# A change to a kernel

A Trainium2 kernel in raw Bass. Each change is traced through the code before it is run; then its result is given, and at the end why.

## The inputs

The reference program's inputs, by name, type and shape:

~~~text
x: float32 [50000, 128]
src: int32 [50000]
dst: int32 [50000]
edge_attr_70: float32 [50000, 70]
edge_weight: float32 [50000]
L0_gnn_W_self0: float32 [128, 128]
L0_gnn_W_neigh0: float32 [128, 128]
L0_gnn_b0: float32 [128]
L0_gnn_W_self1: float32 [128, 128]
L0_gnn_W_neigh1: float32 [128, 128]
L0_gnn_b1: float32 [128]
L1_gnn_Wf: float32 [449, 128]
L1_gnn_bf: float32 [128]
L1_gnn_Wq: float32 [128, 128]
L1_gnn_Wk: float32 [128, 128]
L1_gnn_Wa: float32 [128, 1]
L1_gnn_Wu: float32 [128, 128]
L1_gnn_bu: float32 [128]
L2_gnn_W: float32 [128, 128]
L2_gnn_b: float32 [128]
L2_gnn_bn_gamma: float32 [128]
L2_gnn_bn_beta: float32 [128]
L2_gnn_ln_gamma: float32 [128]
L2_gnn_ln_beta: float32 [128]
L3_gnn_W: float32 [3, 128, 128]
L3_gnn_b: float32 [3, 128]
~~~

## The kernel

This version passes the check below. Parts that the changes do not touch are left out, as marked.

~~~python
from contextlib import ExitStack
import concourse.bass as bass
from concourse import mybir
F32 = mybir.dt.float32
BF16 = mybir.dt.bfloat16
F16 = mybir.dt.float16
I32 = mybir.dt.int32
ALU = mybir.AluOpType
ACT = mybir.ActivationFunctionType
AX = mybir.AxisListType
P = 128
N_REAL = 50000
D = 128
TILES = 392
NP = TILES * P
STEPS = 2 * TILES
# ... lines 17 to 24 stand in the diff
EF = 65
ZW = 130
EPS = 1e-5
WARM = 16
CHUNKS = [(c * P, min(P, TILES - c * P)) for c in range((TILES + P - 1) // P)]
class Signal:
    def __init__(self, handle, base=WARM):
        self.sem, self.base = handle, base
    def at(self, n):
        return n + self.base
    def advance(self, n):
        self.base += n
class Chain:
    def __init__(self, signal, eng, rounds=0, per_round=0):
        self.counter, self.eng, self.start, self.n = signal, eng, rounds * per_round, 0
    def mark(self, ins):
        ins.then_inc(self.counter.sem, 1)
        self.n += 1
        return self.counter.at(self.start + self.n)
    def wait(self, value=None):
        self.eng.wait_ge(self.counter.sem, self.counter.at(self.start + self.n) if value is None else value)
class Signals:
    def __init__(self, make):
        self.all = []
        def sig(name):
            self.all.append(make(name))
# ... lines 51 to 56 stand in the diff
        self.in_t = sig("in_t")
        self.in_copied = sig("in_copied")
        self.mm_done = sig("mm_done")
        self.mm_read = sig("mm_read")
        self.mm2_done = sig("mm2_done")
        self.out_ready = sig("out_ready")
        self.x_ready = sig("x_ready")
        self.h_ready = sig("h_ready")
# ... lines 65 to 84 left out
def setup(k, ctx):
    nc = k.nc
    def sb(name, shape, dt=F32):
        return ctx.enter_context(nc.sbuf_tensor(name, shape, dt))
    def sig(name, base=WARM):
        return Signal(ctx.enter_context(nc.semaphore(name)), base)
    def dram(name, shape, dt=F32):
        return nc.dram_tensor(name, shape, dt, kind="Internal").ap()
    k.ps = ctx.enter_context(nc.psum_tensor("ps", [P, 8, 512], F32))
    k.ident = sb("ident", [P, P])
    k.iota = sb("iota", [P, P])
    k.w = {n: sb("w_" + n, [P, P]) for n in
           ("self0", "neigh0", "self1", "neigh1", "ni", "nj", "ea", "q", "k", "u", "gcn", "g0", "g1", "g2")}
    k.wf_diff = sb("wf_diff", [P, P])
    k.wa = sb("w_a", [P, 1])
    k.bf = sb("b_f", [P, 1])
    k.b = {n: sb("b_" + n, [P, GT, D]) for n in
# ... lines 102 to 123 stand in the diff
    k.rec = {"dst": dram("rec_dst", [NP, 4]), "src": dram("rec_src", [NP, 2])}
# ... lines 125 to 130 stand in the diff
    k.s = Signals(sig)
    k.norm_signals = [[sig(f"{name}{n}") for n in range(2)] for name in
                      ("bn_ready", "stat_ready", "root_ready", "inverse_ready", "factors_ready")]
    return k
def constants_and_loads(k, ins):
    nc, s = k.nc, k.s
    wf = ins["L1_gnn_Wf"]
    loads = [(k.w["self0"][:, :], ins["L0_gnn_W_self0"]), (k.w["neigh0"][:, :], ins["L0_gnn_W_neigh0"]),
# ... lines 139 to 143 left out
             (k.w["g0"][:, :], ins["L3_gnn_W"][0]), (k.w["g1"][:, :], ins["L3_gnn_W"][1]),
             (k.w["g2"][:, :], ins["L3_gnn_W"][2]), (k.wa[:, :], ins["L1_gnn_Wa"]),
             (k.bf[:, :], ins["L1_gnn_bf"].rearrange("(d a) -> d a", a=1)),
             (k.bn_rows[:, 0, :], ins["L2_gnn_bn_gamma"].rearrange("(a d) -> a d", a=1)),
             (k.bn_rows[:, 1, :], ins["L2_gnn_bn_beta"].rearrange("(a d) -> a d", a=1))]
    biases = {"b0": ins["L0_gnn_b0"], "b1": ins["L0_gnn_b1"], "u": ins["L1_gnn_bu"], "gcn": ins["L2_gnn_b"],
              "ln_g": ins["L2_gnn_ln_gamma"], "ln_b": ins["L2_gnn_ln_beta"],
# ... lines 151 to 156 stand in the diff
        made = ctx.enter_context(nc.semaphore("consts_made"))
# ... lines 158 to 169 stand in the diff
            pool.iota(diff_i[:, :], pattern=[[1, P]], base=0, channel_multiplier=-1).then_inc(made, 1)
            for n in range(8):
                pool.dma_start(k.z[n * P:(n + 1) * P, 0:D], ins["x"][0:P, :]).then_inc(k.pool_dma[n].sem, 16)
                k.pool_dma[n].base = 16
            for n in range(8):
                pool.wait_ge(k.pool_dma[n].sem, 16)
            both = [signal for pair in k.norm_signals for signal in pair]
            for signal in k.s.all + both + [k.dve_chain]:
                pool.sem_inc(signal.sem, WARM)
        @block.vector
        def _(dve):
            dve.wait_ge(made, 2)
            dve.tensor_copy(k.iota[:, :], lane_i[:, :])
# ... lines 183 to 189 stand in the diff
            dve.tensor_tensor(k.w["ni"][:, :], k.w["ni"][:, :], k.wf_diff[:, :], ALU.add)
            dve.tensor_tensor(k.w["nj"][:, :], k.w["nj"][:, :], k.wf_diff[:, :], ALU.subtract)
def prepare(k, ins):
    with ExitStack() as ctx:
        starts = {o: ctx.enter_context(k.nc.sbuf_tensor("starts_" + o, [P, TILES + 1], F32))
                  for o in ("src", "dst")}
        order_edges(k, ins, starts)
        for n, o in enumerate(("src", "dst")):
            plan_steps(k, n, o, starts[o])
def order_edges(k, ins, starts):
    nc, s = k.nc, k.s
    keys = ("src", "dst")
    with ExitStack() as ctx:
        def sb(name, shape, dt=F32):
            return ctx.enter_context(nc.sbuf_tensor(name, shape, dt))
        def sem(name):
            return ctx.enter_context(nc.semaphore(name))
# ... lines 207 to 220 left out
        before = sb("before", [P, P], BF16)
# ... lines 222 to 224 left out
        onehot = sb("onehot_tile", [P, 2, 2, TILES], BF16)
        lane_hot = sb("lane_hot", [P, 2, 4, P], BF16)
        products = sb("products", [P, 2, GT, TILES], BF16)
        rec = {"dst": sb("recs_dst", [P, TILES, 4]), "src": sb("recs_src", [P, TILES, 2])}
# ... lines 229 to 233 left out
        staged = {"dst": sb("staged_dst", [P, 2, GT, 4]), "src": sb("staged_src", [P, 2, GT, 2])}
        iotas, loaded, prepared = sem("iotas"), sem("loaded"), sem("prepared")
        above_ready, counted, starts_read = sem("above_ready"), sem("counted"), sem("starts_read")
# ... lines 237 to 239 left out
        with nc.Block() as block:
            @block.sync
            def _(sp):
                sp.dma_start(k.edge_src[:, :], ins["src"].rearrange("(p t) -> p t", p=P)).then_inc(loaded, 16)
                sp.dma_start(k.edge_dst[:, :], ins["dst"].rearrange("(p t) -> p t", p=P)).then_inc(loaded, 16)
                sp.dma_start(ew[:, :], ins["edge_weight"].rearrange("(p t) -> p t", p=P)).then_inc(loaded, 16)
                sp.wait_ge(loaded, 48)
            @block.gpsimd
            def _(pool):
                pool.iota(bins_i[:, :], pattern=[[1, TILES + 1]], base=0, channel_multiplier=0).then_inc(iotas, 1)
                pool.iota(tri_i[:, :], pattern=[[1, P]], base=0, channel_multiplier=-1).then_inc(iotas, 1)
                pool.iota(edge_i[:, :], pattern=[[1, TILES]], base=0, channel_multiplier=TILES).then_inc(iotas, 1)
            @block.vector
            def _(dve):
# ... lines 254 to 260 left out
                dve.tensor_copy(rec["src"][:, :, 1], edge_i[:, :])
# ... lines 262 to 265 left out
                dve.tensor_scalar(lane_i[:, :], node_i["dst"][:, :], 127, None, ALU.bitwise_and)
                dve.tensor_copy(rec["src"][:, :, 0], node_i["src"][:, :])
                dve.tensor_copy(rec["dst"][:, :, 0], node_i["dst"][:, :])
                dve.tensor_copy(rec["dst"][:, :, 1], node_i["src"][:, :])
                c.mark(dve.tensor_copy(rec["dst"][:, :, 2], ew[:, :]))
                c.mark(dve.tensor_copy(part_b[:, :], ew[:, :]))
                c.wait()
# ... lines 273 to 276 left out
                c.wait()
                c.mark(dve.tensor_tensor(rest[0][:, :], ew[:, :], ew_part[0][:, :], ALU.subtract))
                c.wait()
                c.mark(dve.tensor_copy(part_b[:, :], rest[0][:, :]))
                c.wait()
                c.mark(dve.tensor_copy(ew_part[1][:, :], part_b[:, :]))
                c.wait()
                c.mark(dve.tensor_tensor(rest[1][:, :], rest[0][:, :], ew_part[1][:, :], ALU.subtract))
                c.wait()
                c.mark(dve.tensor_copy(part_b[:, :], rest[1][:, :]))
                c.wait()
                ins_ = c.mark(dve.tensor_copy(ew_part[2][:, :], part_b[:, :]))
                c.wait()
                dve.sem_inc(prepared, 1)
                k.dve_chain.advance(c.n)
        with nc.Block() as block:
            @block.vector
            def _(dve):
                with dve.Fori(0, TILES // 2) as it:
                    for n in range(4):
                        o, t = keys[n % 2], it * 2 + n // 2
                        dve.wait_ge(s.step_done.sem, s.step_done.at(it * 4 + n - 3))
                        dve.tensor_scalar(above[:, n, :], bins[:, :], tile_f[o][:, bass.ds(t, 1)], None,
                                          ALU.is_gt).then_inc(s.onehot_ready.sem, 1)
                for n, o in enumerate(keys):
                    dve.wait_ge(s.step_done.sem, s.step_done.at(2 * TILES))
                    dve.tensor_copy(starts[o][:, :], count_ps[o])
            @block.tensor
            def _(pe):
                def count(it, n, first):
                    pe.wait_ge(s.onehot_ready.sem, s.onehot_ready.at(it * 4 + n + 1))
                    pe.matmul(count_ps[keys[n % 2]], ones[:, :], above[:, n, :], start=first, stop=True,
                              skip_group_check=True).then_inc(s.step_done.sem, 1)
                for n in range(4):
                    count(0, n, n < 2)
                with pe.Fori(1, TILES // 2) as it:
                    for n in range(4):
                        count(it, n, False)
# ... lines 315 to 318 left out
        with nc.Block() as block:
            @block.vector
            def _(dve):
# ... lines 322 to 365 left out
                c.wait()
# ... lines 367 to 372 left out
            def _(act):
                act.wait_ge(k.dve_chain.sem, k.dve_end)
                act.activation(k.dinv_w[:, :], k.dinv_w[:, :], ACT.Sqrt)
                act.activation(k.dinv_c[:, :], k.dinv_c[:, :], ACT.Sqrt)
            @block.tensor
            def _(pe):
# ... lines 379 to 399 left out
            def _(pool):
                with pool.Fori(0, GROUPS // 2) as it:
                    for half in range(2):
                        g = it * 2 + half
                        pool.wait_ge(k.dve_chain.sem, k.dve_chain.at(g * 6 + 6))
                        pool.sem_inc(k.pool_pass, 1)
                        for n, o in enumerate(keys):
                            for q in range(GT):
                                pool.indirect_dma_start(
                                    k.rec[o], bass.IndirectOffsetOnAxis(ap=place[:, half, n, q:q + 1], axis=0),
                                    staged[o][:, half, q, :], None).then_inc(k.pool_dma[half].sem, 16)
                for half in range(2):
                    pool.wait_ge(k.pool_dma[half].sem, k.pool_dma[half].at(128 * GROUPS // 2))
# ... lines 413 to 420 left out
def plan_steps(k, number, o, starts):
    nc, s = k.nc, k.s
    with ExitStack() as ctx:
        def sb(name, shape, dt=F32):
            return ctx.enter_context(nc.sbuf_tensor(f"{name}_{o}", shape, dt))
        def sem(name):
            return ctx.enter_context(nc.semaphore(f"{name}_{o}"))
        width = 4 if o == "dst" else 2
        half = STEPS // 2
        recs = sb("sorted", [P, TILES, width])
# ... lines 431 to 442 left out
        ik = sb("ik", [P, STEPS])
        jk = sb("jk", [P, STEPS])
        jk128 = sb("jk128", [P, STEPS])
        row = sb("row", [1, 6, STEPS])
        row_i = sb("row_i", [1, 3, STEPS], I32)
        ls_row = sb("ls_row", [1, 512])
        trash_i = sb("trash_i", [1, STEPS], I32)
        loaded, iotas, ready, transposed, copied = (sem(n) for n in ("recs", "iotas_p", "chosen_r", "trans", "copied"))
        summed, last_ready, last_out, last_in = (sem(n) for n in ("summed", "last_r", "last_out", "last_in"))
        cols = k.rel[o]
        values = [recs[:, :, 0]] + ([recs[:, :, 2]] if o == "dst" else [])
        with nc.Block() as block:
            @block.sync
            def _(sp):
                sp.dma_start(recs[:, :, :], k.rec[o].rearrange("(p t) c -> p t c", p=P)).then_inc(loaded, 16)
                sp.wait_ge(last_ready, 1)
                for c in range(4):
                    sp.dma_start(k.last_step_dram[number, c * P:(c + 1) * P].rearrange("(p a) -> p a", a=1),
                                 last[:, 0, c:c + 1]).then_inc(last_out, 16)
                sp.wait_ge(last_out, 64)
                sp.dma_start(ls_row[:, :], k.last_step_dram[number:number + 1, :]).then_inc(last_in, 16)
                sp.wait_ge(last_in, 16)
                sp.wait_ge(loaded, 16)
            @block.gpsimd
            def _(pool):
# ... lines 468 to 474 stand in the diff
                c = Chain(k.dve_chain, dve)
                dve.wait_ge(iotas, 4)
                dve.tensor_copy(k_f[:, :], k_i[:, :])
# ... lines 478 to 483 stand in the diff
                c.wait()
                c.mark(dve.tensor_scalar(thr[:, 1, :], thr[:, 0, :], -float(P), None, ALU.add))
                c.wait()
                for a in range(2):
                    for n in range(4):
                        c.mark(dve.tensor_scalar(junk[:, :], starts[:, 1:TILES + 1], thr[:, a, n:n + 1], 0.0,
                                                 ALU.is_le, ALU.add, accum_out=last[:, a, n:n + 1]))
                        c.wait()
                c.mark(dve.tensor_tensor(last[:, 0, :], last[:, 0, :], index[:, :], ALU.add))
                c.mark(dve.scalar_tensor_tensor(last[:, 1, :], last[:, 1, :], -1.0, index[:, :], ALU.add, ALU.add))
                c.wait()
                dve.sem_inc(last_ready, 1)
                for n, (_, size) in enumerate(CHUNKS):
                    dve.tensor_scalar(gt[:, n, :], k_f[:, :], last[:, 0, n:n + 1], None, ALU.is_gt)
                    c.mark(dve.tensor_scalar(le[:, n, :], k_f[:, :], last[:, 0, n:n + 1], None, ALU.is_le))
                    c.wait()
                    c.mark(dve.scalar_tensor_tensor(chosen[:, n, :], k_f[:, :], last[:, 1, n:n + 1], le[:, n, :],
                                                    ALU.is_gt, ALU.mult))
                c.wait()
                dve.sem_inc(ready, 1)
                dve.wait_ge(transposed, len(values))
                for v in range(len(values)):
                    for n, (_, size) in enumerate(CHUNKS):
                        to = (node_t, w_t)[v]
                        c.mark(dve.tensor_copy(to[0:size, n, :], k.ps[0:size, v, n * P:(n + 1) * P]))
                c.wait()
                dve.sem_inc(copied, 1)
                dve.wait_ge(summed, 1)
                for h in range(2):
                    c.mark(dve.tensor_copy(ik[:, h * half:(h + 1) * half], k.ps[:, 2 + h, 0:half]))
# ... lines 514 to 520 stand in the diff
                c.mark(dve.tensor_copy(row[:, 2, :], trash_i[:, :]))
                c.wait()
                c.mark(dve.tensor_scalar(jk128[:, :], jk[:, :], float(P), None, ALU.mult))
                dve.tensor_tensor(row[:, 3, :], jk[0:1, :], row[:, 2, :], ALU.subtract)
                c.mark(dve.tensor_copy(row_i[:, 0, :], row[:, 1, :]))
                c.wait()
                for h in range(2):
                    cut = slice(h * half, (h + 1) * half)
                    dve.tensor_tensor(k.rel[o][:, cut], k.ps[:, 4 + h, 0:half], jk128[:, cut], ALU.subtract)
                    if o == "dst":
                        dve.tensor_copy(k.weight[:, cut], k.ps[:, 6 + h, 0:half])
                c.mark(dve.tensor_scalar(row_i[:, 2, :], row[:, 1, :], float(-(-65536 // SLOTS)), None, ALU.mult))
# ... lines 533 to 555 stand in the diff
                pe.wait_ge(loaded, 16)
                for v, value in enumerate(values):
                    for n, (first, size) in enumerate(CHUNKS):
                        mm = pe.transpose(k.ps[0:size, v, n * P:(n + 1) * P], value[:, first:first + size],
                                          k.ident[:, :])
                    mm.then_inc(transposed, 1)
                pe.wait_ge(ready, 1)
                pe.wait_ge(copied, 1)
                for h in range(2):
                    cut = slice(h * half, (h + 1) * half)
                    jobs = [(2, ones, gt), (4, node_t, chosen)] + ([(6, w_t, chosen)] if o == "dst" else [])
                    for bank, lhs, rhs in jobs:
                        for n, (_, size) in enumerate(CHUNKS):
                            l = ones[0:size, :] if lhs is ones else lhs[0:size, n, :]
# ... lines 570 to 664 stand in the diff
    def turn(it, r, groups=None):
        for p, part in enumerate(parts):
            g, slot, rnd = it * RING + (r - p), (r - p) % RING, it - (1 if r < p else 0)
            if groups is None or 0 <= g < groups:
                part(g, slot, rnd)
    for r in range(RING):
        turn(0, r, GROUPS)
# ... lines 672 to 676 left out
def node_pass(k, loads, stores, engines, tallies):
    nc, s = k.nc, k.s
    with nc.Block() as block:
        @block.sync
        def _(sp):
            def body(g, r, it):
                sp.wait_ge(k.pool_dma[r].sem, k.pool_dma[r].at(it * (16 * len(stores))))
                sp.sem_inc(k.sp_pass, 1)
                for buf, table, *cols in loads:
                    c = cols[0] if cols else D
                    sp.dma_start(buf[:, r, :, 0:c], rows(table, g * GT, GT)[:, :, 0:c]
                                 ).then_inc(k.sp_dma[r].sem, 16)
            by_groups(sp, body)
        @block.gpsimd
        def _(pool):
            def body(g, r, it):
                pool.wait_ge(s.out_ready.sem, s.out_ready.at(g + 1))
                pool.sem_inc(k.pool_pass, 1)
                for buf, table in stores:
                    pool.dma_start(rows(table, g * GT, GT), buf[:, r]).then_inc(k.pool_dma[r].sem, 16)
            by_groups(pool, body)
            for r in range(RING):
                pool.wait_ge(k.pool_dma[r].sem, k.pool_dma[r].at(16 * len(stores) * (GROUPS // RING)))
# ... lines 700 to 706 left out
    for signal, n in tallies:
# ... lines 708 to 710 left out
class Norm:
    def __init__(self, k, ctx, number=0):
        self.k = k
        self.bn, self.stat, self.root_sig, self.inverse, self.factor = (x[number] for x in k.norm_signals)
        def sb(name, shape):
            return ctx.enter_context(k.nc.sbuf_tensor(k.name(name), shape, F32))
        self.stats, self.mv = sb("bn_stats", [P, RING, GT, 6]), sb("mean_var", [P, RING, GT, 2])
        self.root, self.scale = sb("root", [P, RING, GT]), sb("rstd", [P, RING, GT])
        self.shift = sb("shift", [P, RING, GT])
    def statistics(self, dve, x, g, r):
# ... lines 721 to 723 left out
        dve.sem_inc(self.k.dve_pass, 1)
# ... lines 725 to 731 left out
    def factors(self, dve, g, r, extra=None):
        n = 2 if extra is not None else 1
        dve.wait_ge(self.root_sig.sem, self.root_sig.at(g + 1))
        dve.reciprocal(self.scale[:, r, :], self.root[:, r, :]).then_inc(self.inverse.sem, 1)
# ... lines 736 to 740 left out
        dve.scalar_tensor_tensor(self.shift[:, r, :], self.mv[:, r, :, 0], -1.0, self.scale[:, r, :],
                                 ALU.mult, ALU.mult).then_inc(self.factor.sem, 1)
    def apply(self, act, g, r, out, x, func):
        act.wait_ge(self.factor.sem, self.factor.at(g + 1))
        for q in range(GT):
            ins = act.activation(out[:, r, q, :], x[:, r, q, :], func, bias=self.shift[:, r, q:q + 1],
                                 scale=self.scale[:, r, q:q + 1])
# ... lines 748 to 751 left out
def ring_buffer(k, ctx, name, width=D):
    return ctx.enter_context(k.nc.sbuf_tensor(k.name(name), [P, RING, GT, width], F32))
def pair_buffer(k, ctx, name):
    return ctx.enter_context(k.nc.sbuf_tensor(k.name(name), [P, 2, GT, D], F32))
def bank(k, n):
    return k.ps[:, n, :].rearrange("p (t d) -> p t d", t=GT)
def norm_pass(k, x, out):
    s = k.s
    with ExitStack() as ctx:
        xb, hb = ring_buffer(k, ctx, "x"), ring_buffer(k, ctx, "h")
        norm = Norm(k, ctx)
        def vector(dve):
            def stats(g, r, it):
                dve.wait_ge(k.sp_dma[r].sem, k.sp_dma[r].at((it + 1) * 16))
# ... lines 766 to 776 left out
def sage_pass(k, h, w_self, w_neigh, bias, out, x=None, x_out=None):
    s = k.s
    with ExitStack() as ctx:
# ... lines 780 to 785 left out
        loads = [(hb, h), (ab, k.agg)] + ([(xb, x)] if x is not None else [])
# ... lines 787 to 789 left out
        def scalar(act):
            def copy(g, r, it):
                b = r % 2
                landed(act, r, it)
                act.wait_ge(s.h_t.sem, s.h_t.at(bank_free(g, r)))
                for q in range(GT):
                    ins = act.activation(mean[:, b, q, :], ab[:, r, q, :], ACT.Copy,
                                         scale=k.mean_scale[:, bass.ds(g * GT + q, 1)])
                ins.then_inc(s.part_ready.sem, 1)
                act.wait_ge(s.in_t.sem, s.in_t.at(g + 1))
                act.wait_ge(s.mm_done.sem, s.mm_done.at(bank_free(g, r)))
                act.copy(h_t[:, b], bank(k, b)).then_inc(s.in_copied.sem, 1)
# ... lines 802 to 811 left out
        def tensor(pe):
            def turn(g, r, it):
# ... lines 814 to 835 left out
        def vector(dve):
            def copy(g, r, it):
                b = r % 2
                dve.wait_ge(s.h_t.sem, s.h_t.at(g + 1))
                dve.wait_ge(s.mm_done.sem, s.mm_done.at(bank_free(g, r)))
                dve.tensor_copy(a_t[:, b], bank(k, 2 + b)).then_inc(s.h_copied.sem, 1)
            def add(g, r, it):
# ... lines 843 to 861 left out
def attention_pass(k, h, x, x_out, out):
    s = k.s
    with ExitStack() as ctx:
# ... lines 865 to 870 left out
        loads = [(hb, h), (ab, k.agg_src, D + 1), (xb, x)]
        def landed(eng, r, it):
            eng.wait_ge(k.sp_dma[r].sem, k.sp_dma[r].at((it + 1) * (16 * len(loads))))
        def scalar(act):
# ... lines 875 to 884 left out
            def scaled(g, r, it):
                act.wait_ge(s.mm2_done.sem, s.mm2_done.at(g + 1))
                for q in range(GT):
                    ins = act.activation(ob[:, r, q, :], bank(k, 6 + r % 2)[:, q, :], ACT.Copy,
                                         scale=k.dinv_w[:, bass.ds(g * GT + q, 1)])
                ins.then_inc(s.out_ready.sem, 1)
            by_groups(act, first, lambda g, r, it: None, normed, lambda g, r, it: None, scaled)
        def tensor(pe):
            def turn(g, r, it):
# ... lines 894 to 923 left out
        def vector(dve):
            def add(g, r, it):
# ... lines 926 to 943 left out
            def copy(g, r, it):
                b = r % 2
                dve.wait_ge(s.h_t.sem, s.h_t.at(g + 1))
                dve.wait_ge(s.mm2_done.sem, s.mm2_done.at(bank_free(g, r)))
                dve.tensor_copy(n_t[:, b], bank(k, 2 + b)).then_inc(s.h_copied.sem, 1)
# ... lines 949 to 953 left out
def elu_pass(k, table, out):
    s, nc = k.s, k.nc
    with ExitStack() as ctx:
# ... lines 957 to 960 left out
        def vector(dve):
            dve.memset(ones[:, :], 1.0).then_inc(ones_ready, 1)
            def first(g, r, it):
# ... lines 964 to 966 left out
                for q in range(GT):
                    ins = dve.scalar_tensor_tensor(tb[:, r, q, :], ab[:, r, q, :],
# ... lines 969 to 1015 left out
def batch_factors(k):
    nc = k.nc
    with ExitStack() as ctx:
        def sb(name, shape):
            return ctx.enter_context(nc.sbuf_tensor(name, shape, F32))
# ... lines 1021 to 1025 left out
        with nc.Block() as block:
            @block.vector
            def _(dve):
# ... lines 1029 to 1056 left out
            def _(act):
                act.wait_ge(var_ready, 1)
                act.activation(sq[:, :], sq[:, :], ACT.Sqrt, bias=k.eps[0:1, 0:1]).then_inc(root_ready, 1)
            @block.tensor
            def _(pe):
                pe.wait_ge(rows_ready, 1)
                pe.matmul(k.ps[:, 2, 0:2 * D], ones[:, :], factor[:, :, :].rearrange("p n d -> p (n d)"),
                          start=True, stop=True).then_inc(spread, 1)
def batch_pass(k, o, x, x_out, out):
    s = k.s
    with ExitStack() as ctx:
        eb, xb, yb, ob = (ring_buffer(k, ctx, n) for n in ("o", "x", "y", "out"))
        inner, outer = Norm(k, ctx, 0), Norm(k, ctx, 1)
        def vector(dve):
# ... lines 1071 to 1079 left out
            def add(g, r, it):
# ... lines 1081 to 1100 left out
def gcn_pass(k, table, w, bias, out, x=None):
    s = k.s
    with ExitStack() as ctx:
# ... lines 1104 to 1106 left out
        loads = [(ab, k.agg), (tb, table)] + ([(xb, x)] if x is not None else [])
        def landed(eng, r, it):
            eng.wait_ge(k.sp_dma[r].sem, k.sp_dma[r].at((it + 1) * (16 * len(loads))))
        def vector(dve):
            def add(g, r, it):
                landed(dve, r, it)
                dve.tensor_tensor(ab[:, r], ab[:, r], tb[:, r], ALU.add).then_inc(s.first_add.sem, 1)
            def finish(g, r, it):
                dve.wait_ge(s.mm_done.sem, s.mm_done.at(g + 1))
                for q in range(GT):
                    ins = dve.scalar_tensor_tensor(tb[:, r, q, :], bank(k, 4 + r % 2)[:, q, :],
# ... lines 1118 to 1125 left out
            def copy(g, r, it):
                act.wait_ge(s.in_t.sem, s.in_t.at(g + 1))
                act.wait_ge(s.mm_done.sem, s.mm_done.at(bank_free(g, r)))
                act.copy(sum_t[:, r % 2], bank(k, r % 2)).then_inc(s.in_copied.sem, 1)
# ... lines 1130 to 1159 left out
    scale = float(D) ** -0.5
    with ExitStack() as ctx:
        def sb(name, shape, dt=F32):
            return ctx.enter_context(nc.sbuf_tensor(name, shape, dt))
# ... lines 1164 to 1166 left out
        staged = sb("staged_ij", [P, 2, 2, GT], I32)
# ... lines 1168 to 1177 left out
        ps = k.ps
# ... lines 1179 to 1265 left out
                def stage(g, b, it):
                    act.wait_ge(k.pool_dma[b].sem, k.pool_dma[b].at(it * (16 * 2 * GT)))
                    act.copy(staged[:, b, 0, :], k.edge_src[:, bass.ds(g * GT, GT)])
                    act.copy(staged[:, b, 1, :], k.edge_dst[:, bass.ds(g * GT, GT)]
                             ).then_inc(s.idx_staged.sem, 1)
                def copy(g, b, it):
                    act.wait_ge(s.in_t.sem, s.in_t.at(g + 1))
                    act.copy(ni_t[:, b, :], ps[:, B_NI, :]).then_inc(s.in_copied.sem, 1)
                    act.copy(ea_t[0:EF, b, :], ps[0:EF, B_EA, :]).then_inc(s.in_copied.sem, 1)
# ... lines 1275 to 1295 left out
                def copy(g, b, it):
                    dve.wait_ge(s.in_t.sem, s.in_t.at(g + 1))
                    dve.tensor_copy(nj_t[:, b, :], ps[:, B_NJ, :]).then_inc(s.in_copied.sem, 1)
                    dve.wait_ge(k.sp_dma[b].sem, k.sp_dma[b].at((it + 1) * 16))
                    dve.tensor_scalar(mask[:, b, :], ea[:, b, :, 0], 8.0, None, ALU.is_lt
                                      ).then_inc(s.mask_ready.sem, 1)
# ... lines 1302 to 1337 left out
        for signal, n in ((s.in_t, 1), (s.in_copied, 3), (s.h_t, 1), (s.mm_done, 1), (s.k_ready, 1),
                          (s.g_ready, 1), (s.u_ready, 1), (s.idx_staged, 1), (s.q_ready, 1),
                          (s.exp_ready, 1), (s.a_ready, 2), (s.mask_ready, 1), (s.f_ready, 1),
                          (s.prod_ready, 1), (s.um_ready, 1), (s.z_ready, 1), (k.dve_chain, 2)):
# ... lines 1342 to 1345 left out
    def name(text):
        k.names += 1
        return f"{text}_{k.names}"
# ... lines 1349 to 1376 left out
        for n, step in enumerate(steps[:stop]):
# ... lines 1378 to 1384 left out
def kernel(**inputs):
# ... lines 1386 to 1390 left out
    for name in NAMES:
# ... lines 1392 to 1397 left out
        ins[name] = nc.dram_tensor(name, a.shape, mybir.dt.from_np(a.dtype), kind="ExternalInput").ap()
# ... lines 1399 to 1402 left out
~~~

## The check

Each version is built for the chip and then run in the instruction-level simulator with its race detector on. The run must end, and the outputs must be finite and agree with the reference within bounds. A version can fail by a data race, a semaphore race, a deadlock, NaN or inf, wrong values, a read of memory that it has not written, or a refusal by the build. The simulator fills memory that was never written with NaN and refuses most reads of bytes that still belong to an earlier tile. The race detector takes semaphore waits and drains, with what follows from them, as order. Queue order serves between TensorE's matmuls and transposes, except in the row-tile case below; on another engine it does not order a compute instruction's write after an earlier compute instruction's read, whatever the distance. It also counts as data races, when nothing orders them, two engines on one PSUM bank and 32-partition quadrant, reads included; two matmuls from different row tiles of one tiling mode into one bank and quadrant; and two Pool instructions in which different Q7 cores both read or both write the same 16 partitions, the cores being counted from each operand's start partition. A wait on an engine's compute instruction covers its earlier compute instructions. Most reads of SBUF or PSUM bytes last written under another tensor's name are refused, padding included.

## Change 1, to the kernel above

~~~diff
--- before.py
+++ after.py
@@ -17,8 +17,10 @@
 GT = 4
 GROUPS = TILES // GT
 RING = 7
-SPG = 8
-SGROUPS = STEPS // SPG
+SPARE = 8
+HALF = 4
+REGION = 8
+SPT = 16
 SLOTS = RING * GT
 LANDING = 2
 EA = 70
@@ -51,6 +53,7 @@
             return self.all[-1]
         self.tiles_ready = sig("tiles_ready")
         self.idx_staged = sig("idx_staged")
+        self.cols_staged = sig("cols_staged")
         self.onehot_ready = sig("onehot_ready")
         self.step_done = sig("step_done")
         self.acc_done = sig("acc_done")
@@ -102,22 +105,22 @@
            ("b0", "b1", "u", "gcn", "ln_g", "ln_b", "g0", "g1", "g2", "bn_a", "bn_b")}
     k.bn_rows = sb("bn_rows", [1, 2, D])
     k.eps = sb("eps", [P, 1])
-    k.rel = {o: sb("rel_" + o, [P, STEPS + GT]) for o in ("dst", "src")}
-    k.keep = {o: sb("keep_" + o, [P, STEPS]) for o in ("dst", "src")}
-    k.weight = sb("weight_dst", [P, STEPS + GT])
-    k.idx = {o: sb("idx_" + o, [P, TILES], I32) for o in ("dst", "src")}
+    k.rel = {o: sb("rel_" + o, [P, STEPS + SPT]) for o in ("dst", "src")}
+    k.keep = {o: sb("keep_" + o, [P, STEPS + SPT]) for o in ("dst", "src")}
+    k.weight = sb("weight_dst", [P, STEPS + SPT])
+    k.idx = {o: sb("idx_" + o, [P, TILES + SLOTS], I32) for o in ("dst", "src")}
     k.edge_src = sb("edge_src", [P, TILES], I32)
     k.edge_dst = sb("edge_dst", [P, TILES], I32)
     k.ctl_slot = {o: sb("ctl_slot_" + o, [1, STEPS], I32) for o in ("dst", "src")}
-    k.ctl_out = {o: sb("ctl_out_" + o, [1, STEPS], I32) for o in ("dst", "src")}
-    k.ctl_ready = {o: sb("ctl_ready_" + o, [1, SGROUPS], I32) for o in ("dst", "src")}
+    k.ctl_out = {o: sb("ctl_out_" + o, [1, 2, STEPS // 2], I32) for o in ("dst", "src")}
+    k.ctl_ready = {o: sb("ctl_ready_" + o, [1, STEPS // REGION], I32) for o in ("dst", "src")}
     k.ctl_free = {o: sb("ctl_free_" + o, [1, GROUPS], I32) for o in ("dst", "src")}
     k.mean_scale = sb("mean_scale", [P, TILES])
     k.dinv_w = sb("dinv_w", [P, TILES])
     k.dinv_c = sb("dinv_c", [P, TILES])
     k.table = [dram(f"table{n}", [NP, D]) for n in range(2)]
-    k.agg = dram("agg", [NP + SPG * P, D])
-    k.agg_src = dram("agg_src", [NP + SPG * P, ZW])
+    k.agg = dram("agg", [NP + SPARE * P, D])
+    k.agg_src = dram("agg_src", [NP + SPARE * P, ZW])
     k.z = dram("z", [NP, ZW])
     k.res = [dram(f"residual{n}", [NP, D]) for n in range(2)]
     k.elu_out = dram("elu_out", [NP, D])
@@ -125,6 +128,8 @@
     k.last_step_dram = dram("last_step", [2, 512])
     k.sp_dma = [sig(f"sp_dma{n}", 0) for n in range(8)]
     k.pool_dma = [sig(f"pool_dma{n}", 0) for n in range(8)]
+    k.sp_store = [sig(f"sp_store{n}", 0) for n in range(SPT // HALF)]
+    k.act_store = [sig(f"act_store{n}", 0) for n in range(SPT // HALF)]
     k.dve_chain = sig("dve_chain")
     k.pool_pass, k.dve_pass, k.sp_pass = (ctx.enter_context(nc.semaphore(n)) for n in
                                           ("pool_pass", "dve_pass", "sp_pass"))
@@ -151,6 +156,10 @@
               "g0": ins["L3_gnn_b"][0], "g1": ins["L3_gnn_b"][1], "g2": ins["L3_gnn_b"][2]}
     for name, b in biases.items():
         loads.append((k.b[name][:, 0, :], b.partition_broadcast(P)))
+    sp_loads = loads[len(k.act_store):]
+    sp_signals = k.sp_store + [k.sp_dma[n % 8] for n in range(len(sp_loads) - len(k.sp_store))]
+    for signal in k.act_store + sp_signals:
+        signal.advance(16)
     with ExitStack() as ctx:
         lane_i = ctx.enter_context(nc.sbuf_tensor("lane_i", [P, P], I32))
         diff_i = ctx.enter_context(nc.sbuf_tensor("diff_i", [P, P], I32))
@@ -158,12 +167,16 @@
         block = ctx.enter_context(nc.Block())
         @block.sync
         def _(sp):
-            for n, (to, of) in enumerate(loads):
-                sp.dma_start(to, of).then_inc(k.sp_dma[n % 8].sem, 16)
-            for n in range(8):
-                count = len(loads[n::8])
-                sp.wait_ge(k.sp_dma[n].sem, 16 * count)
-                k.sp_dma[n].base = 16 * count
+            for signal, (to, of) in zip(sp_signals, sp_loads):
+                sp.dma_start(to, of).then_inc(signal.sem, 16)
+            for signal in k.sp_store + k.sp_dma:
+                sp.wait_ge(signal.sem, signal.base)
+        @block.scalar
+        def _(act):
+            for signal, (to, of) in zip(k.act_store, loads):
+                act.dma_start(to, of).then_inc(signal.sem, 16)
+            for signal in k.act_store:
+                act.wait_ge(signal.sem, signal.base)
         @block.gpsimd
         def _(pool):
             pool.iota(lane_i[:, :], pattern=[[1, P]], base=0, channel_multiplier=0).then_inc(made, 1)
@@ -183,7 +196,9 @@
             dve.tensor_scalar(k.ident[:, :], diff_i[:, :], 0.0, None, ALU.is_equal)
             dve.memset(k.eps[:, :], EPS)
             for n in range(8):
-                dve.wait_ge(k.sp_dma[n].sem, 16 * len(loads[n::8]))
+                dve.wait_ge(k.sp_dma[n].sem, k.sp_dma[n].base)
+            for signal in k.sp_store + k.act_store:
+                dve.wait_ge(signal.sem, signal.base)
             for name in biases:
                 for t in range(1, GT):
                     dve.tensor_copy(k.b[name][:, t, :], k.b[name][:, 0, :])
@@ -468,7 +483,7 @@
                 pool.iota(k_i[:, :], pattern=[[1, STEPS]], base=0, channel_multiplier=0).then_inc(iotas, 1)
                 pool.iota(thr_i[:, :], pattern=[[P * P, 4]], base=P - 1, channel_multiplier=P).then_inc(iotas, 1)
                 pool.iota(index_i[:, :], pattern=[[P, 4]], base=0, channel_multiplier=1).then_inc(iotas, 1)
-                pool.iota(trash_i[:, :], pattern=[[0, STEPS // SPG], [1, SPG]], base=TILES,
+                pool.iota(trash_i[:, :], pattern=[[0, STEPS // SPARE], [1, SPARE]], base=TILES,
                           channel_multiplier=0).then_inc(iotas, 1)
             @block.vector
             def _(dve):
@@ -478,6 +493,8 @@
                 dve.tensor_copy(index[:, :], index_i[:, :])
                 dve.memset(ones[:, :], 1.0)
                 dve.memset(k.rel[o][:, STEPS:], -1.0)
+                dve.memset(k.keep[o][:, STEPS:], 0.0)
+                dve.memset(k.idx[o][:, TILES:], 0)
                 if o == "dst":
                     dve.memset(k.weight[:, STEPS:], 0.0)
                 c.mark(dve.tensor_copy(thr[:, 0, :], thr_i[:, :]))
@@ -514,7 +531,7 @@
                 c.wait()
                 c.mark(dve.tensor_tensor(jk[:, :], k_f[:, :], ik[:, :], ALU.subtract))
                 dve.memset(k.keep[o][:, 0:1], 0.0)
-                dve.tensor_tensor(k.keep[o][:, 1:], ik[:, 1:], ik[:, 0:STEPS - 1], ALU.not_equal)
+                dve.tensor_tensor(k.keep[o][:, 1:STEPS], ik[:, 1:], ik[:, 0:STEPS - 1], ALU.not_equal)
                 dve.memset(row[:, 0, STEPS - 1:STEPS], 1.0)
                 dve.tensor_tensor(row[:, 0, 0:STEPS - 1], ik[0:1, 1:], ik[0:1, 0:STEPS - 1], ALU.is_equal)
                 dve.tensor_scalar(row[:, 1, :], ik[0:1, :], float(TILES - 1), None, ALU.min)
@@ -533,23 +550,27 @@
                 c.wait()
                 c.mark(dve.tensor_scalar(row_i[:, 2, :], row_i[:, 2, :], 16, None, ALU.arith_shift_right))
                 c.wait()
-                dve.scalar_tensor_tensor(k.ctl_slot[o][:, :], row_i[:, 2, :], -float(SLOTS), row_i[:, 0, :],
-                                         ALU.mult, ALU.add)
+                c.mark(dve.scalar_tensor_tensor(row_i[:, 2, :], row_i[:, 2, :], -float(SLOTS), row_i[:, 0, :],
+                                                ALU.mult, ALU.add))
+                c.wait()
+                row_width = D if o == "dst" else ZW
+                dve.tensor_scalar(k.ctl_slot[o][:, :], row_i[:, 2, :], float(row_width), None, ALU.mult)
                 c.mark(dve.tensor_tensor(row[:, 4, :], row[:, 3, :], row[:, 0, :], ALU.mult))
                 c.mark(dve.tensor_scalar(row_i[:, 1, :], row_i[:, 0, :], 2, None, ALU.arith_shift_right))
                 c.wait()
                 c.mark(dve.tensor_tensor(row[:, 5, :], row[:, 4, :], row[:, 2, :], ALU.add))
-                dve.tensor_scalar(k.ctl_ready[o][:, :], row_i[:, 1, SPG - 1::SPG], 1.0 + LANDING, None,
+                dve.tensor_scalar(k.ctl_ready[o][:, :], row_i[:, 1, REGION - 1::REGION], 1.0 + LANDING, None,
                                   ALU.add)
                 c.wait()
-                dve.tensor_copy(k.ctl_out[o][:, :], row[:, 5, :])
+                for parity in range(2):
+                    dve.tensor_scalar(k.ctl_out[o][:, parity, :], row[:, 5, parity::2], float(P), None, ALU.mult)
                 dve.wait_ge(last_in, 16)
                 lag = SLOTS // GT
                 dve.memset(k.ctl_free[o][:, 0:lag], 0)
                 dve.tensor_scalar(k.ctl_free[o][:, lag:], ls_row[:, GT - 1:(GROUPS - lag) * GT:GT], 1.0, None,
                                   ALU.add)
                 dve.wait_ge(loaded, 16)
-                dve.tensor_copy(k.idx[o][:, :], recs[:, :, 1])
+                dve.tensor_copy(k.idx[o][:, 0:TILES], recs[:, :, 1])
                 k.dve_chain.advance(c.n)
             @block.tensor
             def _(pe):
@@ -570,95 +591,154 @@
                             mm = pe.matmul(k.ps[:, bank + h, 0:half], l, rhs[0:size, n, cut],
                                            start=(n == 0), stop=(n == len(CHUNKS) - 1))
                 mm.then_inc(summed, 1)
+def level(k, pool, signals):
+    top = max(signal.base for signal in signals)
+    for signal in signals:
+        if signal.base < top:
+            pool.sem_inc(signal.sem, top - signal.base)
+            signal.base = top
+    return top
 def sum_over_nodes(k, o, table, width, out, weighted=False):
     nc, s = k.nc, k.s
     cols = D if width == D else D + 1
+    turns = STEPS // SPT
+    counted = (s.onehot_ready, s.step_done, s.acc_done)
+    top = max(signal.base for signal in counted)
     with ExitStack() as ctx:
-        ring = ctx.enter_context(nc.sbuf_tensor(k.name("ring"), [P, SLOTS, width], F32))
-        acc = ctx.enter_context(nc.sbuf_tensor(k.name("acc"), [P, SPG, width], F32))
-        hot = ctx.enter_context(nc.sbuf_tensor(k.name("hot"), [P, SPG, P], F32))
-        staged = ctx.enter_context(nc.sbuf_tensor(k.name("staged"), [P, RING, GT], I32))
+        def sb(name, shape, dt=F32):
+            return ctx.enter_context(nc.sbuf_tensor(k.name(name), shape, dt))
+        ring = sb("ring", [P, SLOTS * width])
+        acc = sb("acc", [P, SPT, width])
+        hot = sb("hot", [P, 2 * HALF, P])
+        staged = sb("staged", [P, 2, SLOTS], I32)
+        rel, keep = sb("rel_now", [P, SPT]), sb("keep_now", [P, SPT])
+        weight = sb("weight_now", [P, SPT])
         block = ctx.enter_context(nc.Block())
-        @block.scalar
-        def _(act):
-            with act.Fori(0, GROUPS // RING) as it:
-                for r in range(RING):
-                    act.wait_ge(k.pool_dma[r].sem, k.pool_dma[r].at(it * (GT * 16)))
-                    act.copy(staged[:, r, :], k.idx[o][:, bass.ds((it * RING + r) * GT, GT)]
-                             ).then_inc(s.idx_staged.sem, 1)
         @block.gpsimd
         def _(pool):
+            level(k, pool, counted)
+            def stage(turn, b):
+                pool.tensor_copy(staged[:, b, :], k.idx[o][:, bass.ds(turn * SLOTS, SLOTS)]
+                                 ).then_inc(s.idx_staged.sem, 1)
             def announce(rounds, r):
                 pool.wait_ge(k.pool_dma[r].sem, k.pool_dma[r].at(rounds * (GT * 16)))
                 pool.sem_inc(s.tiles_ready.sem, 1)
-            with pool.Fori(0, GROUPS // RING) as it:
-                for r in range(RING):
-                    g = it * RING + r
-                    free = pool.value_load(k.ctl_free[o][0:1, bass.ds(g, 1)], min_val=0, max_val=STEPS)
-                    announce(it + (1 if r >= LANDING else 0), (r - LANDING) % RING)
-                    pool.wait_ge(s.step_done.sem, s.step_done.at(free))
-                    pool.sem_inc(k.pool_pass, 1)
-                    pool.wait_ge(s.idx_staged.sem, s.idx_staged.at(g + 1))
-                    pool.sem_inc(k.pool_pass, 1)
-                    for q in range(GT):
-                        pool.indirect_dma_start(
-                            ring[:, r * GT + q, :], None, table,
-                            bass.IndirectOffsetOnAxis(ap=staged[:, r, q:q + 1], axis=0)
-                        ).then_inc(k.pool_dma[r].sem, 16)
+            stage(0, 0)
+            with pool.Fori(0, GROUPS // RING // 2) as pair:
+                for b in range(2):
+                    it = pair * 2 + b
+                    for r in range(RING):
+                        g = it * RING + r
+                        free = pool.value_load(k.ctl_free[o][0:1, bass.ds(g, 1)], min_val=0, max_val=STEPS)
+                        announce(it + (1 if r >= LANDING else 0), (r - LANDING) % RING)
+                        if r == LANDING:
+                            stage(it + 1, 1 - b)
+                        if r == 0:
+                            pool.wait_ge(s.idx_staged.sem, s.idx_staged.at(it + 1))
+                            pool.sem_inc(k.pool_pass, 1)
+                        pool.wait_ge(s.step_done.sem, s.step_done.at(free))
+                        pool.sem_inc(k.pool_pass, 1)
+                        for q in range(r * GT, (r + 1) * GT):
+                            pool.indirect_dma_start(
+                                ring[:, q * width:(q + 1) * width], None, table,
+                                bass.IndirectOffsetOnAxis(ap=staged[:, b, q:q + 1], axis=0)
+                            ).then_inc(k.pool_dma[r].sem, 16)
             for r in range(RING - LANDING, RING):
                 announce(GROUPS // RING, r)
         @block.vector
         def _(dve):
-            def onehot(step, slot):
-                dve.wait_ge(s.step_done.sem, s.step_done.at(step - SPG + 1))
-                scale = (k.weight[:, bass.ds(step, 1)], ALU.mult) if weighted else (None, ALU.bypass)
-                dve.tensor_scalar(hot[:, slot, :], k.iota[:, :], k.rel[o][:, bass.ds(step, 1)], scale[0],
-                                  ALU.is_equal, scale[1]).then_inc(s.onehot_ready.sem, 1)
-            dve.memset(acc[:, SPG - 1, :], 0.0)
-            for q in range(GT):
-                onehot(q, q)
-            with dve.Fori(0, SGROUPS) as m:
-                for q in range(SPG):
-                    step = m * SPG + q
-                    onehot(step + GT, (q + GT) % SPG)
-                    dve.wait_ge(s.step_done.sem, s.step_done.at(step + 1))
-                    dve.wait_ge(s.acc_done.sem, s.acc_done.at(step))
-                    dve.wait_ge(k.sp_dma[q].sem, k.sp_dma[q].at(m * 16))
-                    dve.scalar_tensor_tensor(acc[:, q, 0:cols], acc[:, (q - 1) % SPG, 0:cols],
-                                             k.keep[o][:, bass.ds(step, 1)], k.ps[:, q % 4, 0:cols],
-                                             ALU.mult, ALU.add).then_inc(s.acc_done.sem, 1)
+            def onehots(half, staged_count, done):
+                if staged_count is not None:
+                    dve.wait_ge(s.cols_staged.sem, staged_count)
+                dve.wait_ge(s.step_done.sem, done)
+                for n in range(HALF):
+                    q = (half * HALF + n) % SPT
+                    scale = (weight[:, q:q + 1], ALU.mult) if weighted else (None, ALU.bypass)
+                    dve.tensor_scalar(hot[:, q % (2 * HALF), :], k.iota[:, :], rel[:, q:q + 1], scale[0],
+                                      ALU.is_equal, scale[1]).then_inc(s.onehot_ready.sem, 1)
+            dve.memset(acc[:, SPT - 1, :], 0.0)
+            onehots(0, s.cols_staged.at(1), top)
+            with dve.Fori(0, turns) as it:
+                now = dve.snap(it * SPT + top)
+                count = [dve.snap(now + q) if q else now for q in range(SPT + 1)]
+                regions = dve.snap(it * 2 + s.cols_staged.base)
+                stored = dve.snap(it * (HALF // 2 * 16) + k.sp_store[0].base)
+                for half in range(SPT // HALF):
+                    region = {1: 2, 3: 3}.get(half)
+                    onehots(half + 1, regions + region if region else None, count[half * HALF])
+                    dve.wait_ge(k.sp_store[half].sem, stored)
+                    dve.wait_ge(k.act_store[half].sem, stored)
+                    for n in range(HALF):
+                        q = half * HALF + n
+                        dve.wait_ge(s.step_done.sem, count[q + 1])
+                        dve.wait_ge(s.acc_done.sem, count[q])
+                        dve.scalar_tensor_tensor(acc[:, q, 0:cols], acc[:, (q - 1) % SPT, 0:cols],
+                                                 keep[:, q:q + 1], k.ps[:, q % 8, 0:cols],
+                                                 ALU.mult, ALU.add).then_inc(s.acc_done.sem, 1)
         @block.tensor
         def _(pe):
-            with pe.Fori(0, SGROUPS) as m:
+            with pe.Fori(0, turns * 2) as m:
+                now = pe.snap(m * REGION + top)
                 need = pe.value_load(k.ctl_ready[o][0:1, bass.ds(m, 1)], min_val=1, max_val=GROUPS + LANDING)
+                places = nc.values_load_multi_w_load_instructions(
+                    k.ctl_slot[o][0:1, bass.ds(m * REGION, REGION)], engines=[pe.engine], min_val=0,
+                    max_val=(SLOTS - 1) * width, skip_runtime_bounds_check_because="worked out by plan_steps")[1]
                 pe.wait_ge(s.tiles_ready.sem, s.tiles_ready.at(need))
-                for q in range(SPG):
-                    step = m * SPG + q
-                    slot = pe.value_load(k.ctl_slot[o][0:1, bass.ds(step, 1)], min_val=0, max_val=SLOTS - 1)
-                    pe.wait_ge(s.onehot_ready.sem, s.onehot_ready.at(step + 1))
-                    pe.wait_ge(s.acc_done.sem, s.acc_done.at(step - 3))
-                    pe.matmul(k.ps[:, q % 4, 0:cols], hot[:, q, :],
-                              ring[:, bass.ds(slot, 1), 0:cols].rearrange("p a d -> p (a d)"),
+                for q in range(REGION):
+                    if q % HALF == 0:
+                        pe.wait_ge(s.onehot_ready.sem, now + (q + HALF))
+                        pe.wait_ge(s.acc_done.sem, now + (q - HALF))
+                    pe.matmul(k.ps[:, q, 0:cols], hot[:, q, :], ring[:, bass.ds(places[q], cols)],
                               start=True, stop=True).then_inc(s.step_done.sem, 1)
         @block.sync
         def _(sp):
-            with sp.Fori(0, SGROUPS) as m:
-                for q in range(SPG):
-                    step = m * SPG + q
-                    to = sp.value_load(k.ctl_out[o][0:1, bass.ds(step, 1)], min_val=0, max_val=TILES + SPG - 1)
-                    sp.wait_ge(s.acc_done.sem, s.acc_done.at(step + 1))
-                    sp.sem_inc(k.sp_pass, 1)
-                    sp.dma_start(out[bass.ds(to * P, P), 0:cols], acc[:, q, 0:cols]
-                                 ).then_inc(k.sp_dma[q].sem, 16)
-            for q in range(SPG):
-                sp.wait_ge(k.sp_dma[q].sem, k.sp_dma[q].at(SGROUPS * 16))
+            with sp.Fori(0, turns) as it:
+                now = sp.snap(it * SPT + top)
+                for region in range(2):
+                    rows_to = nc.values_load_multi_w_load_instructions(
+                        k.ctl_out[o][0:1, 0, bass.ds((it * 2 + region) * HALF, HALF)], engines=[sp.engine],
+                        min_val=0, max_val=NP + SPARE * P - P, skip_runtime_bounds_check_because="worked out by plan_steps")[1]
+                    for n, to in enumerate(rows_to):
+                        q = region * REGION + 2 * n
+                        sp.wait_ge(s.acc_done.sem, now + (q + 1))
+                        sp.sem_inc(k.sp_pass, 1)
+                        sp.dma_start(out[bass.ds(to, P), 0:cols], acc[:, q, 0:cols]
+                                     ).then_inc(k.sp_store[q // HALF].sem, 16)
+            for half in range(SPT // HALF):
+                sp.wait_ge(k.sp_store[half].sem, k.sp_store[half].at(turns * (HALF // 2 * 16)))
+        @block.scalar
+        def _(act):
+            def stage_columns(step, region):
+                cut = slice(region * REGION, (region + 1) * REGION)
+                act.copy(rel[:, cut], k.rel[o][:, bass.ds(step, REGION)])
+                if weighted:
+                    act.copy(weight[:, cut], k.weight[:, bass.ds(step, REGION)])
+                act.copy(keep[:, cut], k.keep[o][:, bass.ds(step, REGION)]).then_inc(s.cols_staged.sem, 1)
+            for region in range(2):
+                stage_columns(region * REGION, region)
+            with act.Fori(0, turns) as it:
+                now = act.snap(it * SPT + top)
+                for region in range(2):
+                    rows_to = nc.values_load_multi_w_load_instructions(
+                        k.ctl_out[o][0:1, 1, bass.ds((it * 2 + region) * HALF, HALF)], engines=[act.engine],
+                        min_val=0, max_val=NP + SPARE * P - P, skip_runtime_bounds_check_because="worked out by plan_steps")[1]
+                    for n, to in enumerate(rows_to):
+                        q = region * REGION + 2 * n + 1
+                        act.wait_ge(s.acc_done.sem, now + (q + 1))
+                        act.dma_start(out[bass.ds(to, P), 0:cols], acc[:, q, 0:cols]
+                                      ).then_inc(k.act_store[q // HALF].sem, 16)
+                    stage_columns((it + 1) * SPT + region * REGION, region)
+            for half in range(SPT // HALF):
+                act.wait_ge(k.act_store[half].sem, k.act_store[half].at(turns * (HALF // 2 * 16)))
         for r in range(RING):
             k.pool_dma[r].advance(GT * 16 * (GROUPS // RING))
-        for q in range(SPG):
-            k.sp_dma[q].advance(SGROUPS * 16)
-        s.idx_staged.advance(GROUPS)
+        for half in range(SPT // HALF):
+            k.sp_store[half].advance(turns * (HALF // 2 * 16))
+            k.act_store[half].advance(turns * (HALF // 2 * 16))
+        s.idx_staged.advance(GROUPS // RING + 1)
+        s.cols_staged.advance(2 * turns + 2)
         s.tiles_ready.advance(GROUPS + LANDING)
-        s.onehot_ready.advance(STEPS + GT)
+        s.onehot_ready.advance(STEPS + HALF)
         s.step_done.advance(STEPS)
         s.acc_done.advance(STEPS)
 def by_groups(eng, *parts):
~~~

### Trace

1. The hunks in order.
- Constants: SPG=8 is split into SPARE=8, HALF=4, REGION=8, SPT=16.
- Signals: `cols_staged` is added.
- Setup: `rel`, `keep` and `weight` become STEPS+16 wide, and `idx` TILES+28. `ctl_out` is split by parity, and `ctl_ready` has 98 entries. `agg` and `agg_src` have NP+8*128 rows.
- Signals: four `sp_store` and four `act_store` are added with base 0.
- Constant loads: four go to ACT and the rest to SP. The DVE waits follow.
- `plan_steps`: the trash iota is renamed, the pads get memsets, the `keep` slice is bounded, `ctl_slot` is scaled by row width, and `ctl_out` by P.
- `level` is added, and `sum_over_nodes` is rewritten. Indices are staged on Pool, columns on ACT, `acc` has 16 slots, PSUM has 8 banks, and stores are split between SP (even) and ACT (odd).

2. Constant loads. `sp_loads = loads[4:]`, and `sp_signals` has 4 + (len-4) entries, so the zips match. Every `sp_store` and `act_store` gets one DMA and base 16. Both issuing engines and DVE wait for the full `signal.base`, after all advances. DVE therefore reads landed weights.

3. Pads and shapes. ACT's last staging starts at 49*16 = 784 and ends at 800, the width of `rel`, `keep` and `weight`. DVE writes the pads with `dve.memset(k.rel[o][:, STEPS:], -1.0)`, the `keep` memset, and the `weight` memset for dst. `idx` is read up to 15*28 = 420 = TILES+28, and its tail is memset to 0. `ctl_out` is read up to (97)*4+4 = 392. `ctl_ready` takes `row_i[:, 1, 7::8]`, which is 98 values. All are in bounds and written.

4. Control arithmetic. `row_i[:, 2]` becomes the remainder under a mark and wait, then is scaled into `ctl_slot`. The maximum is 27*130, which is exact. `ctl_out` has maximum 399*128 = 51072, also exact, and `row[:, 5]` is waited for first. PE slices `ring[:, ds(place, cols)]` at multiples of the width, matching the gathers, if dst is called with width D and src with ZW. The calls are left out.

5. Does leveling race with the counters? Lines 315-318 and 413-420 are left out; if they bring onehot to 1584, step to 1192 and acc to 800 for the first pass, Pool adds 392 to step and 784 to acc. PE's first acc wait is acc >= 1580, which only Pool can meet, since DVE's first acc increment follows `wait_ge(acc_done, count[0])`. On the next pass onehot is 2372 and the other two are 2368. DVE waits for step >= 2372 before its first one-hot, and PE cannot increment step before one-hots exist. So Pool's +4 is the only possible source. PE's q=4 wait on acc >= 2372 also can be met only by Pool, since DVE's first acc increment stands behind DVE's wait for that value. This closes on the `top` waits.

6. Pool staging. Turn 0: `stage(0, 0)` gives 1, and the wait at r=0 is at(1). At r=2, `announce(it+1, 0)` has just run; before it in this turn came the announces of slots 5 and 6 of the previous turn. All DMAs of turn it-1 have landed, so overwriting `staged[:, 1-b]` is ordered after their index reads. Turn 1 waits at(2), which was staged in turn 0. The total of 15 matches the advance of 14+1. The copy covers 128 partitions from partition 0, so each Q7 core keeps its own sixteen. The semaphore wait stands between copy and use.

7. PSUM banks. PE at q=0 waits acc >= now-4, so steps now-8..now-5, which used banks 0-3, have been consumed. At q=4 it waits acc >= now, which frees banks 4-7. DVE reads `q % 8`, the same bank that PE wrote. PE never shares a bank with DVE at once.

8. One-hots. Turn 0: `onehots(0)` fills hot 0-3, and at half 0 `onehots(1)` fills 4-7. At half 1 `onehots(2)` waits step >= now+4, so hot 0-3 are no longer read. At half 3, `onehots(4)` reads rel 0-3 of the next turn after cols_staged >= 2it+3. Counts 1 and 2 are the prologue, and 3 is the staging in turn 0 region 0, so the numbers agree. In turn 48 the wait is 99 and ACT produces 100. ACT overwrites region 0 after acc >= now+8, and DVE has read those rel and keep columns by then. Region 1 is overwritten after now+16, which is equally safe.

9. Is there a cycle? ACT stages region 0 after 8 accumulations. DVE needs that at half 3, having done 12. PE needs tiles for an eight-step region, as before; the ring holds seven groups with two groups of landing lag. No cycle appears.

10. `acc` buffers. At half h, DVE waits for `sp_store[h]` and `act_store[h]` at it*32+base. Each engine issues two stores per half, so 32 per turn is right, and no next-turn increment can arrive before the wait. The bases are equal at 16. The SBUF side of the stores is ordered.

11. What about the DRAM side of the stores? The destination is `(jk - trash)*row0 + trash`, with trash from `pattern=[[0, STEPS // SPARE], [1, SPARE]], base=TILES`, or TILES + step % 8. A step whose next `ik` differs goes to trash, so about half of the 784 steps do. Steps k and k+8 share one trash block. Before, `dve.wait_ge(k.sp_dma[q].sem, k.sp_dma[q].at(m * 16))` with q = step % 8 meant that the store of k had landed before the accumulation of k+8.

12. Now take turn 1, q=1 and q=9, both trash on an alternating path. Both go to block TILES+1. Store q=1 increments `act_store[0]`, and store q=9 increments `act_store[2]`. ACT issues q=9 after acc >= now+10. DVE reached that accumulation after waiting `act_store[2]` at turn 0's total; its `act_store[0]` wait was also only for turn 0. Nothing waits for turn 1's q=1 store. The same holds for q=9 of turn 1 against q=1 of turn 2: half 0 there waits for `act_store[0]`, not `act_store[2]`.

13. Could the common queue order them? Steps k and k+8 have equal parity, so both stores are on one engine. The Trainium skill's DMA page says that two DMAs through one engine or queue are not ordered in their writes, and that only the full completion semaphore orders them. The two writes to DRAM rows (TILES+1)*128 and on are therefore unordered. With 784 steps and only 392 output tiles, repeats at distance 8 are practically certain. The trash rows are not read for results, so values would stay correct.

14. Remaining: Pool `tensor_copy` of int32 in SBUF is legal, and ACT copies fp32 SBUF to SBUF. SBUF growth is about 5 KB in a phase whose total is not printed. DVE holds about twenty snapped values, and the Trainium skill does not say what the register limit is.

15. Forecast: the handshakes for SBUF, PSUM and counters hold. The one fault met is a write-write race in DRAM on the spare blocks, because sixteen stores may be in flight over eight trash blocks. What remains uncertain is whether the detector treats same-queue stores as ordered.

Verdict before the run: it fails with a data race (chance of passing: 36 in 100).

### Result

The version failed with a data race.

~~~text
RaceCondition: Single-core race (core 0)
WRITE(agg) without proper synchronization with prior op WRITE(agg) that updates sp_store0 to 32, but this WRITE only waited on sp_store0 >= 16. Both are SDMA packets (numbered per (queue, engine) ring, over the whole run, in the order their producers registered them): prior is packets on HWDGE queue of SP (qSPDynamicHW) engines 0,1,2,3,4,5,6,7,8,9,10,11,12,13,14,15 (#137 on engine 0); current is packets on HWDGE queue of SP (qSPDynamicHW) engines 0,1,2,3,4,5,6,7,8,9,10,11,12,13,14,15 (#141 on engine 0): same ring (engine 0), but no packet from #137 up to (not including) #141 carries DMB or WB, [cut]
Prior Instruction I-2780 :  SP DMACopy out=[dt.float32@agg_set:R[SP_tmp_2778][[128, 128], [1, 128]], R64[SP_bcreg1_lo:SP_bcreg1_hi]] in=[dt.float32@acc_9_set:[[2048, 128], [1, 128]], R64[SP_bcreg1_lo:SP_bcreg1_hi]] queue=qSPDynamicHW mode=Copy oob_is_err=True cce_op=AluOpType.bypass single_packet=False ant_dge_precooked=True  update:S[sp_store0]+=16
Current Instruction I-2833 :  SP DMACopy out=[dt.float32@agg_set:R[SP_tmp_2831][[128, 128], [1, 128]], R64[SP_bcreg1_lo:SP_bcreg1_hi]] in=[dt.float32@acc_9_set+1024:[[2048, 128], [1, 128]], R64[SP_bcreg1_lo:SP_bcreg1_hi]] queue=qSPDynamicHW mode=Copy oob_is_err=True cce_op=AluOpType.bypass single_packet=False ant_dge_precooked=True  update:S[sp_store2]+=16
  F
~~~

## Trying a fix

Steps 11 to 13 found it: the `agg` writes at `acc` slots 0 (`sp_store0`) and 8 (offset 1024, `sp_store2`) share spare block TILES. `SPARE = 8` must match the sixteen slots of `SPT`, whose reuse waits then order each repeated block.

~~~diff
--- before.py
+++ after.py
@@ -18,5 +18,5 @@
 GROUPS = TILES // GT
 RING = 7
-SPARE = 8
+SPARE = 16
 HALF = 4
 REGION = 8
~~~

Spare blocks now repeat only at distance 16, in the same `acc` slot, where DVE waits for both stores of that half before the accumulation that releases the next store. The iota still fills 784 entries as 49 by 16; both tables and `max_val` grow through `SPARE`, and 407 * 128 stays exact. Only DRAM grows. The chief risk is a later fault that the early stop hid, in staging, counter leveling or a later pass. Chance of passing: 80 in 100.

The patched version passed the check.

The passing run confirms `SPARE = 16` on its own, as the one hunk tried; the patched version was not run on a chip. It cures the fault and gives up only DRAM: eight more spare blocks in `agg` and in `agg_src`. "must match" is too strong: any divisor of 784 from 16 up repeats no sooner than the waits allow, 28 for one. "Both stores of that half" is loose: a half has four stores, two on each engine, and DVE waits for all four through two semaphores. Waiting in DVE for the store eight steps earlier would also mend it, but would give up store overlap.

## Why change 1 failed

The deciding rule stands in the message and in the Trainium skill's DMA page: one ring does not order two writes, so a store to a repeated destination must be ordered after the earlier store has landed, for instance by a wait on that store's full count.

On a chip the writes are unordered too, but the printed passes read only `GROUPS * GT` blocks (0 to 391), so the spare rows are never used and only the checker objects.

The trace in hindsight. Steps 11 to 13 decided it, and they hold.

The result settles the doubt of step 15: the detector does not take stores on the same queue as ordered. Step 5 rested on left-out lines 315-318 and 413-420 for the first counter bases, and step 4 on the calls left out. The patched version, which differs from the failing one only in `SPARE`, shows that neither these nor the SBUF total and snapped values of step 14 stop the check.

To carry over. When a change deepens a ring of buffers whose stores also fall on a rotating set of scratch destinations in DRAM, check that the destinations repeat no sooner than the wait on the earlier store; sharing one DMA queue does not order two writes.
